# Re-ordered software pipeline of the per-block GNN loop: projections and one-hot node matrices built one block earlier, with PE, DVE, ACT and Pool schedules rewoven

A Trainium2 kernel in raw Bass, reviewed for correctness before it was run.

## The reference

~~~python
import numpy as np
import jax
import jax.numpy as jnp
def _softmax(x, axis=-1):
    return jax.nn.softmax(x, axis=axis)
def _gelu(x):
    return jax.nn.gelu(x, approximate=True)
def _silu(x):
    return jax.nn.silu(x)
def _sigmoid(x):
    return jax.nn.sigmoid(x)
def _layernorm(x, axis=-1, eps=1e-05):
    m = jnp.mean(x, axis=axis, keepdims=True)
    v = jnp.var(x, axis=axis, keepdims=True)
    return (x - m) / jnp.sqrt(v + eps)
def _scatter_add(tgt, idx, src, axis=0):
    return tgt.at[idx].add(src)
def _segment_sum(src, seg, n):
    return jax.ops.segment_sum(src, seg, n)
kernel_name = 'mk_gnn_preln_d1_gnn_r8_42dbf4'
def setup_inputs(seed: int=0):
    np.random.seed(seed)
    _w = jnp.asarray
    def _rec_inputs():
        import jax
        import jax.numpy as jnp
        _gk = jax.random.key(seed)
        x = -0.0003713 + 1 * jax.random.normal(jax.random.fold_in(_gk, 1), (12500, 128), jnp.float32)
        src = jax.random.randint(jax.random.fold_in(_gk, 2), (200000,), 0, 12500, jnp.int32)
        dst = jax.random.randint(jax.random.fold_in(_gk, 3), (200000,), 0, 12500, jnp.int32)
        _o = jnp.argsort(dst, stable=True)
        src = src[_o]
        dst = dst[_o]
        edge_weight = jax.random.uniform(jax.random.fold_in(_gk, 12), (200000,), jnp.float32, 0.0, 0.999999)
        return (x, src, dst, edge_weight)
    x, src, dst, edge_weight = _rec_inputs()
    def _L0_gnn_setup():
        import jax
        import jax.numpy as jnp
        import numpy as np
        N = 12500
        D = 128
        M = 200000
        TOPK = 16
        DECAY_LAMBDA = 1.0
        key = jax.random.key(seed)
        ks = jax.random.split(key, 7)
        scale = 1.0 / np.sqrt(D)
        return {'node_feats': jax.random.normal(ks[0], (N, D), jnp.float32), 'edge_index': jax.random.randint(ks[1], (2, M), 0, N, dtype=jnp.int64), 'edge_dt': jax.random.uniform(ks[2], (M,), jnp.float32), 'W_self': jax.random.normal(ks[3], (D, D), jnp.float32) * scale, 'W_msg': jax.random.normal(ks[4], (D, D), jnp.float32) * scale, 'W_Q': jax.random.normal(ks[5], (D, D), jnp.float32) * scale, 'W_K': jax.random.normal(ks[6], (D, D), jnp.float32) * scale}
    _L0_gnn_all = _L0_gnn_setup()
    _L0_gnn_in = {k: v for k, v in _L0_gnn_all.items() if k in ('W_self', 'W_msg', 'W_Q', 'W_K')}
    del _L0_gnn_all
    return {'x': x, 'src': src, 'dst': dst, 'edge_weight': edge_weight, 'L0_gnn_W_self': _L0_gnn_in['W_self'], 'L0_gnn_W_msg': _L0_gnn_in['W_msg'], 'L0_gnn_W_Q': _L0_gnn_in['W_Q'], 'L0_gnn_W_K': _L0_gnn_in['W_K']}
def reference(x, src, dst, edge_weight, L0_gnn_W_self, L0_gnn_W_msg, L0_gnn_W_Q, L0_gnn_W_K):
    import jax
    import jax.numpy as jnp
    def _L0_gnn_ref(node_feats, edge_index, edge_dt, W_self, W_msg, W_Q, W_K):
        import jax
        import jax.numpy as jnp
        import numpy as np
        N = 12500
        D = 128
        M = 200000
        TOPK = 16
        DECAY_LAMBDA = 1.0
        n, d = node_feats.shape
        src, dst = (edge_index[0], edge_index[1])
        Qv = node_feats @ W_Q.T
        Ku = node_feats @ W_K.T
        score = jnp.einsum('md,md->m', Qv[dst], Ku[src]) * (1.0 / np.sqrt(d))
        score = score * jnp.exp(-DECAY_LAMBDA * edge_dt)
        order = jnp.lexsort((-score, dst))
        dst_s = dst[order]
        src_s = src[order]
        score_s = score[order]
        seg_start = jnp.searchsorted(dst_s, dst_s, side='left')
        rank = jnp.arange(dst_s.shape[0]) - seg_start
        keep = rank < TOPK
        neg_inf = jnp.float32(-jnp.inf)
        score_m = jnp.where(keep, score_s, neg_inf)
        seg_max = jax.ops.segment_max(score_m, dst_s, num_segments=n, indices_are_sorted=True)
        w = jnp.where(keep, jnp.exp(score_m - seg_max[dst_s]), 0.0)
        denom = jax.ops.segment_sum(w, dst_s, num_segments=n, indices_are_sorted=True)
        alpha = w / jnp.where(denom[dst_s] > 0, denom[dst_s], 1.0)
        msgs = node_feats[src_s] @ W_msg.T
        agg = jax.ops.segment_sum(alpha[:, None] * msgs, dst_s, num_segments=n, indices_are_sorted=True)
        return jax.nn.relu(node_feats @ W_self.T + agg)
    edge_index = jnp.stack([src, dst])
    h = jnp.maximum(_layernorm(x, axis=-1), 0.0)
    x = x + _L0_gnn_ref(h, edge_index, edge_weight, L0_gnn_W_self, L0_gnn_W_msg, L0_gnn_W_Q, L0_gnn_W_K)
    return x
_drawn_inputs = setup_inputs
def setup_inputs(seed=0):
    import zlib
    import numpy as np
    out = dict(_drawn_inputs(seed))
    spreads = {}
    factors = {}
    for name, (base, spread) in spreads.items():
        noise = np.random.default_rng([zlib.crc32(name.encode()), seed]).standard_normal(out[name].shape)
        drawn = base * np.exp(spread * noise) if base else spread * noise
        out[name] = jnp.asarray(drawn.astype(out[name].dtype))
    for name, factor in factors.items():
        out[name] = (out[name] * factor).astype(out[name].dtype)
    return out
~~~

## The kernel before

This version passed the check below.

Parts that the change does not touch are left out, as marked.

~~~python
import concourse.bass as bass
from concourse import mybir
from contextlib import ExitStack
class Line:
    def __init__(self, sem, names):
        self.sem, self.names = sem, names
        self.done = 0
    def mark(self, ins, b, name):
        at = b * len(self.names) + self.names.index(name)
        assert at == self.done, (b, name, self.done)
        self.done += 1
        ins.then_inc(self.sem, 1)
    def at(self, b, name):
        return b * len(self.names) + self.names.index(name) + 1
    def wait(self, eng, b, name):
        if b >= 0:
            eng.wait_ge(self.sem, self.at(b, name))
def gnn_kernel(nc, x, src, dst, ew, w_self, w_msg, w_q, w_k, out):
    f32, i32, bf16, i16 = mybir.dt.float32, mybir.dt.int32, mybir.dt.bfloat16, mybir.dt.int16
    ALU, ACT, AX = mybir.AluOpType, mybir.ActivationFunctionType, mybir.AxisListType
    N, D, M = 12500, 128, 200000
    NB, B = 125, 100
    T, TP, SLOT = 18, 18, 48
    DW = 3 * SLOT + 2
    CAP = T * 128
    RUN = 1600
    NR = M // RUN
    MP = M + CAP
    ROWS = 98
    SCALE = 1.0 / D ** 0.5
    NEG = -3.0e38
    TAKEN = -3.4e38
    LEAST = -2.0e38
    TINY = 1.0e-30
    EPS = 1e-5
    GG = [4, 4, 4, 2, 4]
    GQ = [4, 4, 4, 4, 2]
    OC = [0, 6, 12, 18]
    RED = [8, 10]
    GP = [5, 5, 4, 4]
    SURE = 16
    PARTS_G = [(0, 4), (4, 8), (8, 12), (12, 16)]
    CH = [16, 16, 16, 14, 14, 12, 10]
    NCH = len(CH)
    C0 = [sum(CH[:c]) for c in range(NCH + 1)]
    RBC = 3
    CP = [4, 4, 4, 4, 4, 4, 3]
    H = nc.dram_tensor("H_table", [N, D], f32, kind="Internal").ap()
    D16 = nc.dram_tensor("D16_table", [1, MP], i16, kind="Internal").ap()
    META = nc.dram_tensor("META_table", [4, MP], f32, kind="Internal").ap()
    ctx = ExitStack()
    with ctx:
        def sb(name, shape, dt=f32):
            return ctx.enter_context(nc.sbuf_tensor(name, shape, dt))
        def pb(name):
            return ctx.enter_context(nc.psum_tensor(name, [128, 512], f32))
        def sem(name):
            return ctx.enter_context(nc.semaphore(name))
# ... lines 59 to 67 left out
        A = sb("A", [128, 128])
# ... lines 69 to 72 left out
        X = sb("X", [128, ROWS, 128])
# ... lines 74 to 101 left out
        MR = [sb(f"MR{q}", [128, 128]) for q in range(2)]
# ... lines 103 to 112 left out
        P = X[:, 26 + 2 * T:26 + 3 * T, :].rearrange("p t d -> p (t d)")
        junk = X[:, 26 + 3 * T:26 + 4 * T, :].rearrange("p t d -> p (t d)")
        OT = [sb(f"OT{q}", [128, T, 128], bf16) for q in range(3)]
        O = [sb(f"O{q}", [128, T * 128], bf16) for q in range(3)]
# ... lines 117 to 137 left out
        DEG = sb("DEG", [128, B])
        CNT = sb("CNT", [128, B])
# ... lines 140 to 149 left out
        V = sb("V", [128, 3])
# ... lines 151 to 162 left out
        FM = sb("FM", [128, 4])
# ... lines 164 to 167 left out
        FE, FOT, FO, GF, DG, FW, FP, UA, EQ, KP, CU = (X[:, k, :] for k in range(11))
        C1, C2 = X[:, 12:14, :].rearrange("p a b -> p (a b)"), X[:, 14:16, :].rearrange("p a b -> p (a b)")
        FC = 16 + 128
# ... lines 171 to 207 left out
        SEL = ["deg", "pen", "Shm", "Sl", "Sm", "m8a", "top", "mr1", "m8b", "thr", "cnt", "rec", "Vh", "Vr", "Vm", "Vl"]
        VM = Line(sem("VM"), [f"s{g}" for g in range(5)] + ["r0", "r1", "sd", "sh", "sr", "sm", "sl", "sw", "D"])
        VW = Line(sem("VW"), SEL + ["we", "dx", "ge", "gr", "w"])
        VF = Line(sem("VF"), ["fin"])
        VA = Line(sem("VA"), ["idx", "dec", "D01"])
        VB = Line(sem("VB"), ["Gr", "Gl"])
        VO = Line(sem("VO"), ["O0", "O1", "O2"])
        PG = Line(sem("PG"), ["Gx0", "Gx1", "Gx2", "Gx3"])
        PX = Line(sem("PX"), ["Gx4"])
        PT = Line(sem("PT"), [f"T{g}" for g in range(5)])
        PM = Line(sem("PM"), ["agg0", "agg1", "agg2", "agg3", "out"])
        PS_ = Line(sem("PSc"), ["Sc"])
        PW = Line(sem("PW"), ["Wx"])
        PA = Line(sem("PA"), ["mT"])
        PB = Line(sem("PB"), ["hT", "G"])
        LP = Line(sem("LP"), ["P2", "P3"])
        AC = Line(sem("AC"), ["cp"])
        AX_ = Line(sem("AX"), ["den"])
        AE = Line(sem("AE"), ["ed"])
        AT = Line(sem("AT"), [f"T{g}" for g in range(5)])
        AU = Line(sem("AU"), ["U"])
        AM = Line(sem("AM"), ["P0", "P1", "P2", "P3"])
        AB = Line(sem("AB"), ["hT", "Gh", "Gm"])
# ... lines 231 to 256 left out
        VS = Once(s_v, vn)
        AS = Once(s_a, ["dec", "d16", "srcf", "A", "WsT", "WmT"] + ["sq0"] + [f"{k}{c - 1 + (k == 'sq')}" for c in range(1, NCH) for k in ("sq", "h")] + [f"h{NCH - 1}"])
        PS = Once(s_p, ["smp", "A", "WsT", "WmT", "last", "rb"])
        IO = Once(s_io, ["iota", "pidx", "boff", "boffp", "thr", "eid", "cmask", "pad", "pad16", "slot"] +
# ... lines 261 to 269 left out
        PARTS = [(0, 112), (112, 127)]
        R_ = slice(0, NB)
# ... lines 272 to 275 left out
        def fetch(e, v):
            for k in (0, 1, 3):
                last = e.dma_start(FM[:, k:k + 1], META[k, bass.ds(v["e0"], 128)].rearrange("(p a) -> p a", a=1),
                                   allow_slow_non_contiguous=True).then_inc(s_fl, 16)
            return last
        SCORES = [
# ... lines 282 to 299 left out
        BEST = [
# ... lines 301 to 305 left out
        MIX = [
# ... lines 307 to 319 left out
        HEAVY = [
            step("SP", lambda e, v: (e.dma_start(hb[0][R_, :], H[bass.ds(v["b"] * NB, NB), :]).then_inc(s_fl, 16),
                                     e.dma_start(xb[0][R_, :], x[bass.ds(v["b"] * NB, NB), :]).then_inc(s_fl, 16)), 2),
            step("DVE", lambda e, v: (e.memset(UA, 0.0), e.memset(C1[:, 0:16], NEG), e.memset(tie[:, 0:1], 0.0),
                                      e.tensor_copy(bcol[:, :], boff[:, bass.ds(v["b"], 1)]))[-1]),
# ... lines 325 to 338 left out
            step("DVE", lambda e, v: e.scalar_tensor_tensor(ob[0][R_, :], pO[R_, :], 0.0, xb[0][R_, :], ALU.max, ALU.add)),
            step("SP", lambda e, v: e.dma_start(out[bass.ds(v["b"] * NB, NB), :], ob[0][R_, :]).then_inc(s_fl, 16), 1),
        ]
        FLAGS = [
# ... lines 343 to 359 left out
        CLOSE = [step("SP", None)]
        def relay(eng, me):
# ... lines 362 to 368 left out
            def walk(steps):
                behind = 0
                for kind, engine, what, dmas in steps:
# ... lines 372 to 378 left out
                    if engine == me:
# ... lines 380 to 388 left out
                        if dmas > 0:
                            eng.reg_add(mine, mine, 16 * dmas)
                            held(s_fl if me == "SP" else s_fg, mine)
                            eng.sem_inc(s_relay, 1)
                        else:
                            ins.then_inc(s_relay, 1)
                    behind += 1
                if behind:
                    eng.reg_add(place, place, behind)
            def general():
                walk(CLOSE)
                held(s_relay, place)
                some = eng.value_load(hint[0:1, B:B + 1], min_val=0, max_val=B)
                with eng.If(some > 0):
                    with eng.Fori(0, B) as b:
                        v["b"] = b
# ... lines 405 to 412 left out
        def _(eng):
            eng.dma_start(rawi[:, 1:], dst2).then_inc(s_dst, 16)
            eng.dma_start(rawi[1:NR, 0:1], dst2[0:NR - 1, RUN - 1:RUN], allow_slow_non_contiguous=True).then_inc(s_dst, 16)
            for c in range(NCH):
                a, z = C0[c], C0[c + 1]
# ... lines 418 to 447 left out
            def spread(b):
                q = b % 2
                VO.wait(eng, b - 2, "O2")
                r = eng.value_load(alrow[0:1, b:b + 1], min_val=0, max_val=M)
                eng.dma_start(dB[q][:, :], D16[0:1, bass.ds(r, CAP)].to_broadcast([128, CAP])).then_inc(s_db[q], 16)
            def load_h(b):
                q = b % 2
                PB.wait(eng, b - 2, "hT")
                eng.dma_start(hb[q][0:NB, :], H[b * NB:(b + 1) * NB, :]).then_inc(s_hb[q], 16)
            def load_x(b):
                q = b % 2
                VF.wait(eng, b - 2, "fin")
                eng.dma_start(xb[q][0:NB, :], x[b * NB:(b + 1) * NB, :]).then_inc(s_xb[q], 16)
            def store(b):
                VF.wait(eng, b, "fin")
                eng.dma_start(out[b * NB:(b + 1) * NB, :], ob[b % 2][0:NB, :]).then_inc(s_st[b % 2], 16)
            for c in range(NCH):
                a, z = C0[c], C0[c + 1]
# ... lines 466 to 507 left out
        def _(eng):
            small = dict(allow_small_or_imprecise_dtypes=True)
            IO.mark(eng.iota(iota[:, :], pattern=[[1, 128]], base=0, channel_multiplier=0, **small), "iota")
            IO.mark(eng.iota(pidx[:, :], pattern=[[0, 1]], base=0, channel_multiplier=1, **small), "pidx")
            IO.mark(eng.iota(boff[:, :], pattern=[[NB, B]], base=0, channel_multiplier=0, **small), "boff")
            IO.mark(eng.iota(boffp[:, :], pattern=[[NB, B]], base=0, channel_multiplier=1, **small), "boffp")
            IO.mark(eng.iota(thr[:, :], pattern=[[0, 1]], base=0, channel_multiplier=NB, **small), "thr")
            IO.mark(eng.iota(eid, pattern=[[1, RUN]], base=0, channel_multiplier=RUN, **small), "eid")
            IO.mark(eng.iota(cmask[:, :], pattern=[[-1, NR]], base=0, channel_multiplier=1, **small), "cmask")
            VS.wait(eng, "wini")
            eng.indirect_dma_start(out=wrun, out_offset=None, in_=dst2,
                                   in_offset=bass.IndirectOffsetOnAxis(ap=wini[:, 0:1], axis=0)).then_inc(s_run, 16)
            IO.mark(eng.iota(pad[:, :], pattern=[[0, CAP]], base=0, channel_multiplier=-1, **small), "pad")
# ... lines 521 to 523 left out
            for c in range(NCH):
# ... lines 525 to 529 left out
                rows = X[:, C0[c]:C0[c] + CP[c], :]
                IO.mark(eng.tensor_scalar(rows, rows, 0.0, None, ALU.max), f"h{c}")
            VS.wait(eng, "cp")
            VS.wait(eng, "zero")
            eng.wait_ge(s_ht, 16 * nht)
            def gather(b, t, landed):
                q = b % 4
                return eng.indirect_dma_start(
                    out=Et[q][:, t * 128:(t + 1) * 128], out_offset=None, in_=H,
                    in_offset=bass.IndirectOffsetOnAxis(ap=idx[b % 3][:, t:t + 1], axis=0)).then_inc(landed, 16)
            total = eng.alloc_register("total")
# ... lines 541 to 543 left out
                r1 = eng.value_load(alrow[0:1, b + 1:b + 2], min_val=0, max_val=M)
                return eng.snap(r1 - r0, min_val=0, max_val=M)
            n = edges_of(0)
            for b in range(B):
                VA.wait(eng, b, "idx")
                PM.wait(eng, b - 4, "agg3")
                if b == 2:
                    VS.wait(eng, "zero2")
                AC.wait(eng, b - 4, "cp")
                for k, (t0, t1) in enumerate(PARTS_G):
                    for t in range(max(t0, 1 if b else 0), t1 - 1):
                        gather(b, t, s_gp[k])
                    gather(b, t1 - 1, s_gl[k] if k < 3 else s_g[0])
                    if k == 0 and b > 0:
                        eng.wait_ge(s_g[0], total)
                        eng.sem_inc(s_er, 1)
                    if k < 3:
                        eng.wait_ge(s_gp[k], first_three(b, k))
                eng.reg_add(total, total, 16)
                for t in range(SURE, T):
                    with eng.If(n > (t - 1) * 128):
                        gather(b, t, s_g[0])
                        eng.reg_add(total, total, 16)
                if b + 1 < B:
                    n = edges_of(b + 1)
                eng.wait_ge(s_gp[3], first_three(b, 3))
            eng.wait_ge(s_g[0], total)
            eng.sem_inc(s_er, 1)
            walk, general = relay(eng, "Pool")
# ... lines 573 to 575 left out
        def _(eng):
# ... lines 577 to 584 left out
            IO.wait(eng, "pidx")
            VS.mark(eng.tensor_scalar(ident[:, :], iota[:, :], pidx[:, 0:1], None, ALU.is_equal), "ident")
            VS.mark(eng.tensor_scalar(identb[:, :], iota[:, :], pidx[:, 0:1], None, ALU.is_equal), "identb")
            eng.memset(MR[0][:, :], 0.0)
            VS.mark(eng.memset(MR[1][:, :], 0.0), "mr0")
# ... lines 590 to 604 left out
            VS.wait(eng, "winr")
            VS.mark(eng.tensor_scalar(rb[:, :], win[:, :], float(RUN), None, ALU.mult), "win")
            VS.mark(eng.tensor_copy(wini[:, :], win[:, :]), "wini")
            PS.wait(eng, "last")
# ... lines 609 to 611 left out
            VS.wait(eng, "carry")
            VS.mark(eng.tensor_scalar(stt[:, :], stt[:, :], carry[:, 0:1], None, ALU.max), "stt")
            def stats(c):
                a, z = C0[c], C0[c + 1]
# ... lines 616 to 623 left out
                VS.wait(eng, f"dif{c}")
                VS.mark(eng.tensor_scalar(mean[:, a:z], mean[:, a:z], 0.5, None, ALU.mult), f"mean{c}")
                VS.mark(eng.tensor_tensor(dif[:, a:z], dif[:, a:z], dif[:, a:z], ALU.mult), f"sq{c}")
                VS.mark(eng.tensor_tensor(var[:, a:z], st6[:, a:z, 2], st6[:, a:z, 5], ALU.add), f"m2{c}")
# ... lines 628 to 635 left out
            for c in range(NCH + 1):
# ... lines 637 to 647 left out
                if c == RBC + 1:
# ... lines 649 to 651 left out
                    VS.wait(eng, "rbrow")
                    VS.mark(eng.tensor_scalar(alrow[:, :], rbrow[:, :], -128, None, ALU.bitwise_and), "al")
                    VS.wait(eng, "al")
                    VS.mark(eng.tensor_copy(alf[:, :], alrow[:, :]), "alf")
                    VS.mark(eng.tensor_tensor(cprow[:, 1:B + 1], alrow[:, 1:B + 1], alrow[:, 0:B], ALU.subtract), "step")
                    VS.wait(eng, "step")
                    VS.mark(eng.tensor_scalar(cprow[:, 1:B + 1], cprow[:, 1:B + 1], (T - 1) * 128, None, ALU.min), "cp")
            R = slice(0, NB)
            def own(line, b, name, ins):
                line.mark(ins, b, name)
                line.wait(eng, b, name)
            def prep_meta(b):
                q = b % 3
                PA.wait(eng, b, "mT")
                yield VA.mark(eng.tensor_copy(idx[q][:, :], pA[:, 0:TP]), b, "idx")
                yield VA.mark(eng.tensor_copy(dec_[q][:, :], pA[:, 96:96 + TP]), b, "dec")
                yield VA.mark(eng.tensor_tensor(D01[q][:, :, :], iota[:, 0:SLOT].unsqueeze(1).to_broadcast([128, T, SLOT]),
                                                pA[:, 64:64 + TP].unsqueeze(2).to_broadcast([128, T, SLOT]),
                                                ALU.is_equal), b, "D01")
            def rest_of_g(b):
                AB.wait(eng, b, "Gh")
                yield VB.mark(eng.tensor_tensor(Gr[R, :], pB[R, :], G3[b % 2][R, 0, :], ALU.subtract), b, "Gr")
                AB.wait(eng, b, "Gm")
                yield VB.mark(eng.tensor_tensor(G3[b % 2][R, 2, :], Gr[R, :], G3[b % 2][R, 1, :], ALU.subtract), b, "Gl")
            def nodes_of(b):
                q = b % 2
                eng.wait_ge(s_db[q], 16 * (b // 2 + 1))
                PW.wait(eng, b - 3, "Wx")
                for k in range(3):
                    yield VO.mark(eng.tensor_scalar(O[b % 3][:, OC[k] * 128:OC[k + 1] * 128], dB[q][:, OC[k] * 128:OC[k + 1] * 128],
                                                    boffp[:, b:b + 1], None, ALU.is_equal), b, f"O{k}")
            def finish(b):
                q = b % 2
                PM.wait(eng, b, "out")
                eng.wait_ge(s_xb[q], 16 * (b // 2 + 1))
                if b >= 2:
                    eng.wait_ge(s_st[q], 16 * (b // 2))
                yield VF.mark(eng.scalar_tensor_tensor(ob[q][R, :], pO[R, :], 0.0, xb[q][R, :], ALU.max, ALU.add), b, "fin")
            def scores(b):
                for g in range(5):
                    if g < 3:
                        eng.wait_ge(s_gp[g], first_three(b, g))
                        eng.wait_ge(s_gl[g], 16 * (b + 1))
                    else:
                        eng.wait_ge(s_er, b + 1)
                    if g < 4:
                        PG.wait(eng, b, f"Gx{g}")
                    else:
                        PX.wait(eng, b, "Gx4")
                    c0, n = g0[g] * 128, GG[g] * 128
                    if g == 3:
                        PS_.wait(eng, b - 1, "Sc")
                    yield VM.mark(eng.tensor_tensor(junk[:, c0:c0 + n], Et[b % 4][:, c0:c0 + n], gx(g)[:, 0:n], ALU.mult), b, f"s{g}")
                t = 0
                for k in range(2):
                    n = RED[k]
                    VM.wait(eng, b, "s1" if k == 0 else "s4")
                    yield VM.mark(eng.tensor_reduce(s[:, t:t + n], junk[:, t * 128:(t + n) * 128].rearrange("p (t d) -> p t d", d=128),
                                                    AX.X, ALU.add), b, f"r{k}")
                    t += n
            def split_scores(b):
                sv = sd[b % 2]
                VM.wait(eng, b, "r1")
                yield VM.mark(eng.tensor_tensor(sv[:, :], s[:, :], dec_[b % 3][:, :], ALU.mult), b, "sd")
                VM.wait(eng, b, "sd")
                yield VM.mark(eng.tensor_copy(s2[:, :, 1], sv[:, :]), b, "sh")
                VM.wait(eng, b, "sh")
                yield VM.mark(eng.tensor_tensor(sr[:, :], sv[:, :], s2[:, :, 1], ALU.subtract), b, "sr")
                VM.wait(eng, b, "sr")
                yield VM.mark(eng.tensor_copy(s2[:, :, 0], sr[:, :]), b, "sm")
                VM.wait(eng, b, "sm")
                yield VM.mark(eng.tensor_tensor(pL, sr[:, :], s2[:, :, 0], ALU.subtract), b, "sl")
                yield VM.mark(eng.tensor_copy(pHM, s2w), b, "sw")
            def spread_scores(b):
                PS_.wait(eng, b - 1, "Sc")
                VM.wait(eng, b, "sw")
                eng.tensor_tensor(DmW[:, :, 0:SLOT], D01[b % 3][:, :, :],
                                  pHM.unsqueeze(2).to_broadcast([128, T, SLOT]), ALU.mult)
                yield
                yield VM.mark(eng.tensor_tensor(Dm[:, :, 2 * SLOT:3 * SLOT], D01[b % 3][:, :, :],
                                                pL.unsqueeze(2).to_broadcast([128, T, SLOT]), ALU.mult), b, "D")
            def choose(b):
                def sel(name, ins):
                    VW.mark(ins, b, name)
                def after(name):
                    VW.wait(eng, b, name)
                PS_.wait(eng, b, "Sc")
                yield sel("deg", eng.tensor_copy(DEG[R, b:b + 1], pS[R, 3 * SLOT:3 * SLOT + 1]))
# ... lines 740 to 749 left out
                after("m8a")
                yield sel("top", eng.tensor_scalar(V[R, 0:1], v8[R, 0:1], -1.0, None, ALU.mult))
                yield sel("mr1", eng.match_replace(S2[R, :], v8[R, 0:8], Sm[R, :], TAKEN))
                after("mr1")
# ... lines 754 to 768 left out
                yield sel("Vl", eng.tensor_tensor(V3[R, 2, :], Vr[R, :], V3[R, 1, :], ALU.subtract))
            def weights(b):
                eng.wait_ge(PW.sem, PW.at(b, "Wx"))
                yield VW.mark(eng.tensor_reduce(we[:, :, :], pW.rearrange("p t i v -> p t v i"), AX.X, ALU.add), b, "we")
                VW.wait(eng, b, "we")
                yield VW.mark(eng.tensor_tensor(dx[:, :], sd[b % 2][:, :], we[:, :, 0], ALU.add), b, "dx")
                yield VW.mark(eng.tensor_tensor(ge[:, :], sd[b % 2][:, :], we[:, :, 1], ALU.is_ge), b, "ge")
                VW.wait(eng, b, "ge")
                yield VW.mark(eng.tensor_tensor(gr[:, :], ge[:, :], we[:, :, 2], ALU.mult), b, "gr")
                eng.wait_ge(AE.sem, AE.at(b, "ed"))
                AM.wait(eng, b - 1, "P3")
                VW.wait(eng, b, "gr")
                yield VW.mark(eng.tensor_tensor(w[:, :], gr[:, :], ed[:, :], ALU.mult), b, "w")
            def run(*parts):
                parts = list(parts)
                while parts:
                    parts = [p for p in parts if next(p, "end") != "end"]
            def then(*parts):
                for p in parts:
                    yield from p
            def some(b, part):
                return part(b) if 0 <= b < B else iter(())
            run(prep_meta(0))
            run(prep_meta(1))
            run(rest_of_g(0), nodes_of(0))
            eng.wait_ge(s_ht, 16 * nht)
            eng.memset(Et[2][:, 16 * 128:], 0.0)
            VS.mark(eng.memset(Et[3][:, 16 * 128:], 0.0), "zero2")
            walk, general = relay(eng, "DVE")
            for b in range(B + 2):
                picks = some(b - 1, choose)
                for _ in range(4 if b == B - 1 else 0):
                    next(picks)
                if b < B:
                    AC.wait(eng, b - 1, "cp")
                run(then(some(b, scores), some(b, split_scores)), picks, some(b + 2, prep_meta),
                    some(b + 1, nodes_of), some(b + 1, rest_of_g))
                run(some(b - 1, weights), some(b, spread_scores))
                if b == B:
                    eng.sem_inc(s_relay, 1)
                    walk(FLAGS[:2])
                    c = b - 1
                    VW.wait(eng, c, "w")
                    for g in (2, 3):
                        for t in range(p0[g], p0[g] + GP[g]):
                            last = eng.tensor_scalar(weighted(c)[:, t * 128:t * 128 + NB], OT[c % 3][:, t, 0:NB], w[:, t:t + 1], None, ALU.mult)
                        LP.mark(last, 0, f"P{g}")
                    run(some(b - 2, finish))
                    walk(FLAGS[2:])
                else:
                    run(some(b - 2, finish))
            general()
        @block.scalar
        def _(eng):
            VS.wait(eng, "mr0")
            eng.wait_ge(s_ew, 16)
            AS.mark(eng.activation(dec, ewt[:, :], ACT.Exp, bias=zc[0:NR, :], scale=-1.0), "dec")
            VS.wait(eng, "rawd")
            AS.mark(eng.activation(dst16[:, :], rawd[:, 1:], ACT.Copy), "d16")
            eng.wait_ge(s_src, 16)
            AS.mark(eng.activation(srcf, srci, ACT.Copy), "srcf")
            PS.wait(eng, "A")
            AS.mark(eng.activation(A[:, :], pB, ACT.Copy, scale=SCALE), "A")
            PS.wait(eng, "WmT")
            AS.mark(eng.activation(WsT[:, :], pA, ACT.Copy), "WsT")
            AS.mark(eng.activation(WmT[:, :], pT[:, 0:128], ACT.Copy), "WmT")
            for c in range(NCH + 1):
                if c < NCH:
# ... lines 837 to 839 left out
                if c > 0:
                    VS.wait(eng, f"nmr{c - 1}")
                    for r in range(C0[c - 1] + CP[c - 1], C0[c]):
                        last = eng.activation(X[:, r, :], X[:, r, :], ACT.Relu, bias=nmr[:, r:r + 1], scale=rstd[:, r:r + 1])
                    AS.mark(last, f"h{c - 1}")
            def turn(b):
                PM.wait(eng, b - 4, "out")
                eng.wait_ge(PB.sem, PB.at(b, "hT"))
                AB.mark(eng.activation(hT[b % 4][:, 0:NB], pC[:, 0:NB], ACT.Copy), b, "hT")
            def split(b):
                q = b % 2
                eng.wait_ge(PB.sem, PB.at(b, "G"))
                PG.wait(eng, b - 2, "Gx3")
                PX.wait(eng, b - 2, "Gx4")
                AB.mark(eng.activation(G3[q][0:NB, 0, :], pB[0:NB, :], ACT.Copy), b, "Gh")
                VB.wait(eng, b, "Gr")
                AB.mark(eng.activation(G3[q][0:NB, 1, :], Gr[0:NB, :], ACT.Copy), b, "Gm")
            def turned_nodes(b, g):
                eng.wait_ge(PT.sem, PT.at(b, f"T{g}"))
                AT.mark(eng.activation(OT[b % 3][:, q0[g]:q0[g] + GQ[g], :].rearrange("p t n -> p (t n)"),
                                       pT[:, 0:GQ[g] * 128], ACT.Copy), b, f"T{g}")
            def share(b):
                eng.wait_ge(s_er, b)
                PM.wait(eng, b - 4, "agg3")
                at = eng.value_load(cprow[0:1, b:b + 1], min_val=0, max_val=(T - 1) * 128)
                AC.mark(eng.activation(Et[b % 4][:, 0:128], Et[(b - 1) % 4][:, bass.ds(at, 128)], ACT.Copy), b - 1, "cp")
            VS.wait(eng, "cp")
            def mixed(b):
                PM.wait(eng, b, "agg3")
                AU.mark(eng.activation(Us[:, 0:NB], pU[:, 0:NB], ACT.Copy), b, "U")
            def best(b):
                eng.wait_ge(VW.sem, VW.at(b, "m8b"))
                AX_.mark(eng.activation(ex[0:NB, 0:16], v8[0:NB, :], ACT.Exp, bias=V[0:NB, 0:1], accum_out=den[0:NB, :]), b, "den")
            def above(b):
                eng.wait_ge(VW.sem, VW.at(b, "dx"))
                AE.mark(eng.activation(ed[:, :], dx[:, :], ACT.Exp), b, "ed")
            def shares_of(c, g):
                for t in range(p0[g], p0[g] + GP[g]):
                    last = eng.activation(weighted(c)[:, t * 128:t * 128 + NB], OT[c % 3][:, t, 0:NB], ACT.Copy, scale=w[:, t:t + 1])
                AM.mark(last, c, f"P{g}")
            turn(0)
            split(0)
            for g in range(5):
                turned_nodes(0, g)
            for b in range(B + 2):
                if 0 <= b - 2 < B:
                    mixed(b - 2)
                if b + 1 < B:
                    turn(b + 1)
                    split(b + 1)
                    share(b + 1)
                c = b - 1
                if 0 <= c < B:
                    best(c)
                    above(c)
                for g in range(3 if b + 1 < B else 0):
                    turned_nodes(b + 1, g)
                if 0 <= c < B:
                    VW.wait(eng, c, "w")
                    if c < B - 1:
                        PM.wait(eng, c - 1, "agg3")
                for g in range(4):
                    if 0 <= c < B and (c < B - 1 or g < 2):
                        shares_of(c, g)
                    if b + 1 < B and g < 2:
                        turned_nodes(b + 1, g + 3)
            walk, general = relay(eng, "ACT")
            walk(FLAGS)
            general()
        @block.tensor
        def _(eng):
            VS.wait(eng, "rawd")
            VS.wait(eng, "ident")
            PS.mark(eng.matmul(pG[0][:, 0:NR], lhsT=rawd[:, 1:2].to_broadcast([NR, 128]), rhs=ident[0:NR, 0:NR],
                               start=True, stop=True), "smp")
            eng.wait_ge(s_w, 64)
            PS.mark(eng.matmul(pB, lhsT=wts[:, 0, :], rhs=wts[:, 1, :], start=True, stop=True), "A")
            PS.mark(eng.transpose(pA, wts[:, 2, :], ident[:, :]), "WsT")
            PS.mark(eng.transpose(pT[:, 0:128], wts[:, 3, :], ident[:, :]), "WmT")
            VS.wait(eng, "scan")
            PS.mark(eng.matmul(pG[1][0:NR, 0:NR], lhsT=stt[:, RUN - 1:RUN].to_broadcast([NR, NR]),
                               rhs=ident[0:NR, 0:NR], start=True, stop=True), "last")
            VS.wait(eng, "rb")
            PS.mark(eng.matmul(pU[0:1, 0:128], lhsT=rb[:, 0:1], rhs=ident[:, :], start=True, stop=True), "rb")
            def prep_a(b):
                q = b % 2
                eng.wait_ge(s_mr[q], 64 * (b // 2 + 1))
                VA.wait(eng, b - 1, "D01")
                PA.mark(eng.transpose(pA, MR[q][:, :], ident[:, :]), b, "mT")
            def turn(b):
                q = b % 2
                eng.wait_ge(s_hb[q], 16 * (b // 2 + 1))
                VB.wait(eng, b - 1, "Gr")
                PB.mark(eng.transpose(pC[:, 0:NB], hb[q][0:NB, :], ident[0:NB, 0:NB]), b, "hT")
            def project(b):
                AB.wait(eng, b, "hT")
                PB.mark(eng.matmul(pB[0:NB, :], lhsT=hT[b % 4][:, 0:NB], rhs=A[:, :], start=True, stop=True), b, "G")
            def expand(b, g):
                for k in range(GG[g]):
                    t = g0[g] + k
                    for i in range(3):
                        last = eng.matmul(gx(g)[:, k * 128:(k + 1) * 128], lhsT=O[b % 3][0:NB, t * 128:(t + 1) * 128],
                                          rhs=G3[b % 2][0:NB, i, :], start=(i == 0), stop=(i == 2))
                return last
            def turn_nodes(b, g):
                if g == 0:
                    VM.wait(eng, b - 1, "s4")
                else:
                    AT.wait(eng, b, f"T{g - 1}")
                for k in range(GQ[g]):
                    t = q0[g] + k
                    last = eng.matmul(pT[:, k * 128:(k + 1) * 128], lhsT=O[b % 3][0:NB, t * 128:(t + 1) * 128],
                                      rhs=identb[0:NB, :], start=True, stop=True)
                PT.mark(last, b, f"T{g}")
            def nodes(b):
                VO.wait(eng, b, "O2")
                VB.wait(eng, b, "Gl")
                for g in range(5):
                    turn_nodes(b, g)
                    if g < 3:
                        VM.wait(eng, b - 1, f"s{g}")
                        PG.mark(expand(b, g), b, f"Gx{g}")
                AT.wait(eng, b, "T4")
                PX.mark(expand(b, 4), b, "Gx4")
            def nodes_beside_scores(b):
                VM.wait(eng, b - 1, "D")
                PG.mark(expand(b, 3), b, "Gx3")
            def gather_weights(b):
                VW.wait(eng, b, "Vl")
                VW.wait(eng, b - 1, "we")
                for t in range(T):
                    last = eng.matmul(pW[:, t, :, :].rearrange("p i v -> p (i v)"), lhsT=O[b % 3][0:NB, t * 128:(t + 1) * 128],
                                      rhs=V3[0:NB, :, :].rearrange("p i v -> p (i v)"), start=True, stop=True)
                PW.mark(last, b, "Wx")
            def aggregate(d):
                VF.wait(eng, d - 1, "fin")
                for g in range(4):
                    if d < B - 1 or g < 2:
                        AM.wait(eng, d, f"P{g}")
                    else:
                        LP.wait(eng, 0, f"P{g}")
                    for t in range(p0[g], p0[g] + GP[g]):
                        last = eng.matmul(pU[:, 0:NB], lhsT=Et[d % 4][:, t * 128:(t + 1) * 128], rhs=weighted(d)[:, t * 128:t * 128 + NB],
                                          start=(t == 0), stop=(t == T - 1))
                    PM.mark(last, d, f"agg{g}")
            def scatter_scores(b):
                VM.wait(eng, b, "D")
                for t in range(T):
                    last = eng.matmul(pS[:, 0:3 * SLOT + 1], lhsT=OT[b % 3][:, t, :], rhs=Dm[:, t, 0:3 * SLOT + 1], start=(t == 0), stop=(t == T - 1))
                PS_.mark(last, b, "Sc")
            AS.wait(eng, "WmT")
            VS.wait(eng, "rbf")
            prep_a(0)
            prep_a(1)
            turn(0)
            project(0)
            nodes(0)
            nodes_beside_scores(0)
            walk, general = relay(eng, "PE")
            for b in range(B + 2):
                c, d = b - 1, b - 2
                if b + 2 < B:
                    prep_a(b + 2)
                if b + 1 < B:
                    turn(b + 1)
                    project(b + 1)
                if d >= 0:
                    AU.wait(eng, d, "U")
                    eng.matmul(pO[0:NB, :], lhsT=hT[d % 4][:, 0:NB], rhs=WsT[:, :], start=True, stop=False)
                    PM.mark(eng.matmul(pO[0:NB, :], lhsT=Us[:, 0:NB], rhs=WmT[:, :], start=False, stop=True), d, "out")
                if 0 <= c < B:
                    gather_weights(c)
                if b + 1 < B:
                    nodes(b + 1)
                if b < B:
                    AT.wait(eng, b, "T4")
                    VM.wait(eng, b, "D")
                    if b + 1 < B:
                        nodes_beside_scores(b + 1)
                    scatter_scores(b)
                if b == B:
                    walk(FLAGS)
                if 0 <= c < B:
                    aggregate(c)
            general()
_INS = ["x", "src", "dst", "edge_weight", "L0_gnn_W_self", "L0_gnn_W_msg", "L0_gnn_W_Q", "L0_gnn_W_K"]
def kernel(**inputs):
    import numpy as _np
    import concourse.bacc as _bacc
    from concourse import mybir as _mybir
    from concourse.bass_utils import run_bass_kernel_spmd as _run
    nc = _bacc.Bacc("TRN2", target_bir_lowering=False, num_devices=1)
    arrays, args = {}, []
    for name in _INS:
        a = _np.ascontiguousarray(inputs[name])
        arrays[f"in_{name}"] = a
        args.append(nc.dram_tensor(f"in_{name}", a.shape, _mybir.dt.from_np(a.dtype), kind="ExternalInput").ap())
    args.append(nc.dram_tensor("out_0", (12500, 128), _mybir.dt.float32, kind="ExternalOutput").ap())
# ... lines 1038 to 1041 left out
~~~

## The change

The change moves the query projection (`turn`, `project`, the three-way split of G) and the one-hot matrices `O` one block further ahead, so that PE finds its operands ready when an iteration begins. PE interleaves node transposes and expansions with the projection, the output matmuls and the weight gather, so that ACT's evacuations of `pT` hide behind other matmuls. DVE issues the first three score products before the selection chain and spreads the scores before it forms the weights. Pool signals the end of the previous block's gathers before it issues the last gather of the first group.

~~~diff
--- before.py
+++ after.py
@@ -552,12 +552,12 @@
                 AC.wait(eng, b - 4, "cp")
                 for k, (t0, t1) in enumerate(PARTS_G):
                     for t in range(max(t0, 1 if b else 0), t1 - 1):
                         gather(b, t, s_gp[k])
-                    gather(b, t1 - 1, s_gl[k] if k < 3 else s_g[0])
                     if k == 0 and b > 0:
                         eng.wait_ge(s_g[0], total)
                         eng.sem_inc(s_er, 1)
+                    gather(b, t1 - 1, s_gl[k] if k < 3 else s_g[0])
                     if k < 3:
                         eng.wait_ge(s_gp[k], first_three(b, k))
                 eng.reg_add(total, total, 16)
                 for t in range(SURE, T):
@@ -790,21 +790,25 @@
                 return part(b) if 0 <= b < B else iter(())
             run(prep_meta(0))
             run(prep_meta(1))
             run(rest_of_g(0), nodes_of(0))
+            run(rest_of_g(1), nodes_of(1))
             eng.wait_ge(s_ht, 16 * nht)
             eng.memset(Et[2][:, 16 * 128:], 0.0)
             VS.mark(eng.memset(Et[3][:, 16 * 128:], 0.0), "zero2")
             walk, general = relay(eng, "DVE")
             for b in range(B + 2):
                 picks = some(b - 1, choose)
-                for _ in range(4 if b == B - 1 else 0):
-                    next(picks)
                 if b < B:
                     AC.wait(eng, b - 1, "cp")
-                run(then(some(b, scores), some(b, split_scores)), picks, some(b + 2, prep_meta),
-                    some(b + 1, nodes_of), some(b + 1, rest_of_g))
-                run(some(b - 1, weights), some(b, spread_scores))
+                now = then(some(b, scores), some(b, split_scores))
+                for _ in range(3 if b < B else 0):
+                    next(now)
+                run(now, picks, some(b + 2, prep_meta))
+                run(some(b, spread_scores))
+                later_g = some(b + 2, rest_of_g)
+                next(later_g, None)
+                run(some(b - 1, weights))
                 if b == B:
                     eng.sem_inc(s_relay, 1)
                     walk(FLAGS[:2])
                     c = b - 1
@@ -816,8 +820,10 @@
                     run(some(b - 2, finish))
                     walk(FLAGS[2:])
                 else:
                     run(some(b - 2, finish))
+                run(later_g)
+                run(some(b + 2, nodes_of))
             general()
         @block.scalar
         def _(eng):
             VS.wait(eng, "mr0")
@@ -851,10 +857,11 @@
                 eng.wait_ge(PB.sem, PB.at(b, "G"))
                 PG.wait(eng, b - 2, "Gx3")
                 PX.wait(eng, b - 2, "Gx4")
                 AB.mark(eng.activation(G3[q][0:NB, 0, :], pB[0:NB, :], ACT.Copy), b, "Gh")
+            def split_rest(b):
                 VB.wait(eng, b, "Gr")
-                AB.mark(eng.activation(G3[q][0:NB, 1, :], Gr[0:NB, :], ACT.Copy), b, "Gm")
+                AB.mark(eng.activation(G3[b % 2][0:NB, 1, :], Gr[0:NB, :], ACT.Copy), b, "Gm")
             def turned_nodes(b, g):
                 eng.wait_ge(PT.sem, PT.at(b, f"T{g}"))
                 AT.mark(eng.activation(OT[b % 3][:, q0[g]:q0[g] + GQ[g], :].rearrange("p t n -> p (t n)"),
                                        pT[:, 0:GQ[g] * 128], ACT.Copy), b, f"T{g}")
@@ -876,34 +883,43 @@
             def shares_of(c, g):
                 for t in range(p0[g], p0[g] + GP[g]):
                     last = eng.activation(weighted(c)[:, t * 128:t * 128 + NB], OT[c % 3][:, t, 0:NB], ACT.Copy, scale=w[:, t:t + 1])
                 AM.mark(last, c, f"P{g}")
-            turn(0)
-            split(0)
+            for b in range(2):
+                turn(b)
+                split(b)
+                split_rest(b)
             for g in range(5):
                 turned_nodes(0, g)
             for b in range(B + 2):
+                c = b - 1
                 if 0 <= b - 2 < B:
                     mixed(b - 2)
+                if b + 2 < B:
+                    turn(b + 2)
                 if b + 1 < B:
-                    turn(b + 1)
-                    split(b + 1)
+                    turned_nodes(b + 1, 0)
+                if b + 2 < B:
+                    split(b + 2)
+                if b + 1 < B:
                     share(b + 1)
-                c = b - 1
+                    turned_nodes(b + 1, 1)
+                    turned_nodes(b + 1, 2)
                 if 0 <= c < B:
                     best(c)
+                if b + 1 < B:
+                    turned_nodes(b + 1, 3)
+                    turned_nodes(b + 1, 4)
+                if b + 2 < B:
+                    split_rest(b + 2)
+                if 0 <= c < B:
                     above(c)
-                for g in range(3 if b + 1 < B else 0):
-                    turned_nodes(b + 1, g)
-                if 0 <= c < B:
                     VW.wait(eng, c, "w")
                     if c < B - 1:
                         PM.wait(eng, c - 1, "agg3")
                 for g in range(4):
                     if 0 <= c < B and (c < B - 1 or g < 2):
                         shares_of(c, g)
-                    if b + 1 < B and g < 2:
-                        turned_nodes(b + 1, g + 3)
             walk, general = relay(eng, "ACT")
             walk(FLAGS)
             general()
         @block.tensor
@@ -950,21 +966,12 @@
                     t = q0[g] + k
                     last = eng.matmul(pT[:, k * 128:(k + 1) * 128], lhsT=O[b % 3][0:NB, t * 128:(t + 1) * 128],
                                       rhs=identb[0:NB, :], start=True, stop=True)
                 PT.mark(last, b, f"T{g}")
-            def nodes(b):
-                VO.wait(eng, b, "O2")
-                VB.wait(eng, b, "Gl")
-                for g in range(5):
-                    turn_nodes(b, g)
-                    if g < 3:
-                        VM.wait(eng, b - 1, f"s{g}")
-                        PG.mark(expand(b, g), b, f"Gx{g}")
-                AT.wait(eng, b, "T4")
-                PX.mark(expand(b, 4), b, "Gx4")
-            def nodes_beside_scores(b):
-                VM.wait(eng, b - 1, "D")
-                PG.mark(expand(b, 3), b, "Gx3")
+            def output(d):
+                AU.wait(eng, d, "U")
+                eng.matmul(pO[0:NB, :], lhsT=hT[d % 4][:, 0:NB], rhs=WsT[:, :], start=True, stop=False)
+                PM.mark(eng.matmul(pO[0:NB, :], lhsT=Us[:, 0:NB], rhs=WmT[:, :], start=False, stop=True), d, "out")
             def gather_weights(b):
                 VW.wait(eng, b, "Vl")
                 VW.wait(eng, b - 1, "we")
                 for t in range(T):
@@ -990,34 +997,56 @@
             AS.wait(eng, "WmT")
             VS.wait(eng, "rbf")
             prep_a(0)
             prep_a(1)
-            turn(0)
-            project(0)
-            nodes(0)
-            nodes_beside_scores(0)
+            for b in range(2):
+                turn(b)
+                project(b)
+            VO.wait(eng, 0, "O2")
+            VB.wait(eng, 0, "Gl")
+            for g in range(5):
+                turn_nodes(0, g)
+            for g in range(4):
+                PG.mark(expand(0, g), 0, f"Gx{g}")
+            AT.wait(eng, 0, "T4")
+            PX.mark(expand(0, 4), 0, "Gx4")
+            prep_a(2)
             walk, general = relay(eng, "PE")
             for b in range(B + 2):
                 c, d = b - 1, b - 2
                 if b + 2 < B:
-                    prep_a(b + 2)
+                    turn(b + 2)
                 if b + 1 < B:
-                    turn(b + 1)
-                    project(b + 1)
+                    VO.wait(eng, b + 1, "O2")
+                    turn_nodes(b + 1, 0)
+                    VB.wait(eng, b + 1, "Gl")
+                    PG.mark(expand(b + 1, 0), b + 1, "Gx0")
+                if b + 2 < B:
+                    project(b + 2)
+                if b + 1 < B:
+                    turn_nodes(b + 1, 1)
+                    PG.mark(expand(b + 1, 1), b + 1, "Gx1")
                 if d >= 0:
-                    AU.wait(eng, d, "U")
-                    eng.matmul(pO[0:NB, :], lhsT=hT[d % 4][:, 0:NB], rhs=WsT[:, :], start=True, stop=False)
-                    PM.mark(eng.matmul(pO[0:NB, :], lhsT=Us[:, 0:NB], rhs=WmT[:, :], start=False, stop=True), d, "out")
+                    output(d)
+                if b + 1 < B:
+                    turn_nodes(b + 1, 2)
+                    PG.mark(expand(b + 1, 2), b + 1, "Gx2")
+                    turn_nodes(b + 1, 3)
                 if 0 <= c < B:
                     gather_weights(c)
                 if b + 1 < B:
-                    nodes(b + 1)
+                    turn_nodes(b + 1, 4)
                 if b < B:
-                    AT.wait(eng, b, "T4")
                     VM.wait(eng, b, "D")
                     if b + 1 < B:
-                        nodes_beside_scores(b + 1)
+                        PG.mark(expand(b + 1, 3), b + 1, "Gx3")
                     scatter_scores(b)
+                if b + 3 < B:
+                    VW.wait(eng, c, "we")
+                    prep_a(b + 3)
+                if b + 1 < B:
+                    AT.wait(eng, b + 1, "T4")
+                    PX.mark(expand(b + 1, 4), b + 1, "Gx4")
                 if b == B:
                     walk(FLAGS)
                 if 0 <= c < B:
                     aggregate(c)
~~~

## The check

The check is the build for the chip, then a run in the instruction-level simulator with its race detector on. The run must end, and the outputs must be finite and agree with the reference within bounds. The ways it can end:

A. it passes
B. a data race: two accesses to the same memory (SBUF, PSUM or DRAM) that nothing orders, a PSUM bank conflict among them
C. a semaphore race: a wait that different increments can meet, or an increment or clear that is not ordered with a wait and can change what the wait sees
D. deadlock or hang: instructions wait on each other for ever, whether the build finds the cycle, the simulator stops, or the run times out
E. NaN or inf turns up in an output or on the way
F. wrong values: finite, but they differ from the reference by more than the check allows
G. a read of memory that was never written or still holds another tile's data, or an access out of bounds
H. the build refuses the kernel: no space, an operand or instruction that the hardware rules do not allow, or a check of the builder such as low-precision accumulation
I. the chip stops the program with an error

## The review, before the run

**Order of marks.** `Line.mark` asserts program order at build.
- PE emits mT(0), mT(1), mT(2), then mT(b+3); Gx0 to Gx3 and T0 to T4 stay in order. PM runs agg0..agg3(c), out(c), agg0(c+1).
- ACT emits hT, Gh, Gm per block, with `split_rest` after `split`. DVE emits Gr, Gl per block.
- No assertion trips.

**PSUM.** The bank declarations are left out, so the sharing is inferred from the waits.
- pB/pC: `turn(b+2)` waits for Gr(b+1), which follows Gh(b+1). `project` waits for hT. Safe.
- pT/gx(4): `turn_nodes(b+1,0)` waits for s4(b), and `expand(b+1,4)` waits for T4(b+1). Safe.
- pG0..2: the dropped waits on s0..s2 are covered by s4(b), a later mark on the same line.
- pS/gx(3): `expand(b+1,3)` waits for D(b). DVE emits D(b) after all of `choose(b-1)`. s3 waits for Sc(b-1). Safe.
- pA/pW: `prep_a(b+3)` now waits for we(b-1). D01(b+2) precedes Vl(b-1) in DVE order, so the pW write is ordered too.
- pU/pO: `aggregate` waits for fin, and `output` waits for U. Safe.

**SBUF rings.**
- `O[(b+2)%3]` is rewritten after Wx(b-1).
- `G3[(b+2)%2]` is rewritten after Gx3(b) and Gx4(b).
- `Gr` is reused only after Gm, through Gl.
- The three-deep `OT`, `idx` and `D01` rings keep their earlier order.

**Pool.** Moving the last gather of group 0 below the `s_g[0]` wait changes no count, because that gather increments `s_gl[0]`. Safe.

**hT ring: the place that deserves the least trust.** `hT` has four buffers, and ACT's `turn` is unchanged: `PM.wait(eng, b - 4, "out")`.

- Before the change, ACT called `turn(b+1)` in iteration b and so waited for out(b-3). PE had issued that one iteration earlier.
- Now ACT calls `turn(b + 2)` in iteration b and waits for out(b-2). PE issues out(b-2) in the same iteration b, through `output(d)`.
- On PE, `project(b + 2)` comes before `output(d)`, and it begins with `AB.wait(eng, b, "hT")`, which here means hT(b+2).

Numbers for b = 2, the first trip where the wait is active:
- ACT runs `mixed(0)`, then `turn(4)`, which waits for PM ≥ PM.at(0,"out") = 5. After `aggregate(0)` PM stands at 4.
- PE issues the transpose in `turn(4)`, T0(3) and Gx0(3). Then `project(4)` waits for AB ≥ 4·3+1 = 13.
- AB stands at 12 after blocks 0 to 3. The thirteenth increment is the hT(4) copy that ACT has not issued.
- The fifth PM increment is out(0), behind `project(4)` in PE's in-order stream.

ACT waits for PE's output and PE waits for ACT's copy. No other engine increments PM or AB, so nothing breaks the cycle. Blocks 0 and 1 do not meet it, because `turn(2)` and `turn(3)` use negative blocks and `Line.wait` skips them.

Iterations 0 and 1 otherwise drain. T4(2) waits behind `gather_weights(0)`, but ACT runs `best(0)` first. `above(0)` follows `split_rest(3)`, whose Gr(3) DVE issues before `weights(0)`. The SP loop is not shown. It must issue `load_h(4)` before it waits on fin(0), but the cycle exists even with every load on time.

Putting `output(d)` before `project(b + 2)` would clear the cycle, since U(0) is marked before `turn(4)`. A fifth `hT` buffer with a wait on block b-5 would also clear it.

**Numerics.** The arithmetic is unchanged: the same splits, sums and masks.

Chances: A 2%, B 2%, C 1%, D 93%, E 0.5%, F 0.5%, G 0.5%, H 0.5%, I 0%.

Forecast: D.

## The result

The version failed with a data race.

~~~text
RaceCondition: Single-core race (core 0)
WRITE(Gr) without proper synchronization with prior op READ(Gr) which is DVE instruction #194, but this WRITE is only synchronized with DVE instructions through #192.
Prior Instruction I-14510 : DVE TensorTensor wait:S[AB]>=3 out=[dt.bfloat16@G30_set+256:[[384, 125], [1, 128]]] in=[dt.float32@Gr_set:[[128, 125], [1, 128]], dt.bfloat16@G30_set+128:[[384, 125], [1, 128]]] op=AluOpType.subtract  update:S[VB]++1
Current Instruction I-14514 : DVE TensorTensor wait:S[AB]>=5 out=[dt.float32@Gr_set:[[128, 125], [1, 128]]] in=[dt.float32@pBC_set:[[512, 125], [1, 128]], dt.bfloat16@G31_set:[[384, 125], [1, 128]]] op=AluOpType.subtract  update:S[VB]++1
~~~

## The repair

A later version passed the same check. Against the failing version:

~~~diff
--- before.py
+++ after.py
@@ -99,19 +99,19 @@
         alrow = sb("alrow", [1, 128], i32)
         alf = sb("alf", [1, 128])
         cprow = sb("cprow", [1, 128], i32)
         MR = [sb(f"MR{q}", [128, 128]) for q in range(2)]
         dec_ = [sb(f"dec{q}", [128, TP]) for q in range(3)]
         idx = [sb(f"idx{q}", [128, TP], i32) for q in range(3)]
         dB = [a[:, 0:T * 64].bitcast(i16) for a in (rawt, ewtt)]
         hb = [sb(f"hb{q}", [128, 128]) for q in range(2)]
         xb = [sb(f"xb{q}", [128, 128]) for q in range(2)]
-        hT = [sb(f"hT{q}", [128, 128]) for q in range(4)]
+        hT = [sb(f"hT{q}", [128, 128]) for q in range(5)]
         G3 = [sb(f"G3{q}", [128, 3, 128], bf16) for q in range(2)]
         Gr = sb("Gr", [128, 128])
         Et = [sb(f"E{q}", [128, T * 128]) for q in range(2)] + [
             X[:, a:a + T, :].rearrange("p t d -> p (t d)") for a in (26, 26 + T)]
         P = X[:, 26 + 2 * T:26 + 3 * T, :].rearrange("p t d -> p (t d)")
         junk = X[:, 26 + 3 * T:26 + 4 * T, :].rearrange("p t d -> p (t d)")
         OT = [sb(f"OT{q}", [128, T, 128], bf16) for q in range(3)]
         O = [sb(f"O{q}", [128, T * 128], bf16) for q in range(3)]
         D01 = [sb(f"D01{q}", [128, T, SLOT], bf16) for q in range(3)]
@@ -664,18 +664,19 @@
                 q = b % 3
                 PA.wait(eng, b, "mT")
                 yield VA.mark(eng.tensor_copy(idx[q][:, :], pA[:, 0:TP]), b, "idx")
                 yield VA.mark(eng.tensor_copy(dec_[q][:, :], pA[:, 96:96 + TP]), b, "dec")
                 yield VA.mark(eng.tensor_tensor(D01[q][:, :, :], iota[:, 0:SLOT].unsqueeze(1).to_broadcast([128, T, SLOT]),
                                                 pA[:, 64:64 + TP].unsqueeze(2).to_broadcast([128, T, SLOT]),
                                                 ALU.is_equal), b, "D01")
             def rest_of_g(b):
                 AB.wait(eng, b, "Gh")
+                VB.wait(eng, b - 1, "Gl")
                 yield VB.mark(eng.tensor_tensor(Gr[R, :], pB[R, :], G3[b % 2][R, 0, :], ALU.subtract), b, "Gr")
                 AB.wait(eng, b, "Gm")
                 yield VB.mark(eng.tensor_tensor(G3[b % 2][R, 2, :], Gr[R, :], G3[b % 2][R, 1, :], ALU.subtract), b, "Gl")
             def nodes_of(b):
                 q = b % 2
                 eng.wait_ge(s_db[q], 16 * (b // 2 + 1))
                 PW.wait(eng, b - 3, "Wx")
                 for k in range(3):
                     yield VO.mark(eng.tensor_scalar(O[b % 3][:, OC[k] * 128:OC[k + 1] * 128], dB[q][:, OC[k] * 128:OC[k + 1] * 128],
@@ -843,21 +844,21 @@
                     a, z = C0[c], C0[c + 1]
                     VS.wait(eng, f"var{c}")
                     AS.mark(eng.activation(rstd[:, a:z], var[:, a:z], ACT.Sqrt, bias=epsc[:, :], scale=1.0 / D), f"sq{c}")
                 if c > 0:
                     VS.wait(eng, f"nmr{c - 1}")
                     for r in range(C0[c - 1] + CP[c - 1], C0[c]):
                         last = eng.activation(X[:, r, :], X[:, r, :], ACT.Relu, bias=nmr[:, r:r + 1], scale=rstd[:, r:r + 1])
                     AS.mark(last, f"h{c - 1}")
             def turn(b):
-                PM.wait(eng, b - 4, "out")
+                PM.wait(eng, b - 5, "out")
                 eng.wait_ge(PB.sem, PB.at(b, "hT"))
-                AB.mark(eng.activation(hT[b % 4][:, 0:NB], pC[:, 0:NB], ACT.Copy), b, "hT")
+                AB.mark(eng.activation(hT[b % 5][:, 0:NB], pC[:, 0:NB], ACT.Copy), b, "hT")
             def split(b):
                 q = b % 2
                 eng.wait_ge(PB.sem, PB.at(b, "G"))
                 PG.wait(eng, b - 2, "Gx3")
                 PX.wait(eng, b - 2, "Gx4")
                 AB.mark(eng.activation(G3[q][0:NB, 0, :], pB[0:NB, :], ACT.Copy), b, "Gh")
             def split_rest(b):
                 VB.wait(eng, b, "Gr")
                 AB.mark(eng.activation(G3[b % 2][0:NB, 1, :], Gr[0:NB, :], ACT.Copy), b, "Gm")
@@ -943,19 +944,19 @@
                 VA.wait(eng, b - 1, "D01")
                 PA.mark(eng.transpose(pA, MR[q][:, :], ident[:, :]), b, "mT")
             def turn(b):
                 q = b % 2
                 eng.wait_ge(s_hb[q], 16 * (b // 2 + 1))
                 VB.wait(eng, b - 1, "Gr")
                 PB.mark(eng.transpose(pC[:, 0:NB], hb[q][0:NB, :], ident[0:NB, 0:NB]), b, "hT")
             def project(b):
                 AB.wait(eng, b, "hT")
-                PB.mark(eng.matmul(pB[0:NB, :], lhsT=hT[b % 4][:, 0:NB], rhs=A[:, :], start=True, stop=True), b, "G")
+                PB.mark(eng.matmul(pB[0:NB, :], lhsT=hT[b % 5][:, 0:NB], rhs=A[:, :], start=True, stop=True), b, "G")
             def expand(b, g):
                 for k in range(GG[g]):
                     t = g0[g] + k
                     for i in range(3):
                         last = eng.matmul(gx(g)[:, k * 128:(k + 1) * 128], lhsT=O[b % 3][0:NB, t * 128:(t + 1) * 128],
                                           rhs=G3[b % 2][0:NB, i, :], start=(i == 0), stop=(i == 2))
                 return last
             def turn_nodes(b, g):
                 if g == 0:
@@ -963,19 +964,19 @@
                 else:
                     AT.wait(eng, b, f"T{g - 1}")
                 for k in range(GQ[g]):
                     t = q0[g] + k
                     last = eng.matmul(pT[:, k * 128:(k + 1) * 128], lhsT=O[b % 3][0:NB, t * 128:(t + 1) * 128],
                                       rhs=identb[0:NB, :], start=True, stop=True)
                 PT.mark(last, b, f"T{g}")
             def output(d):
                 AU.wait(eng, d, "U")
-                eng.matmul(pO[0:NB, :], lhsT=hT[d % 4][:, 0:NB], rhs=WsT[:, :], start=True, stop=False)
+                eng.matmul(pO[0:NB, :], lhsT=hT[d % 5][:, 0:NB], rhs=WsT[:, :], start=True, stop=False)
                 PM.mark(eng.matmul(pO[0:NB, :], lhsT=Us[:, 0:NB], rhs=WmT[:, :], start=False, stop=True), d, "out")
             def gather_weights(b):
                 VW.wait(eng, b, "Vl")
                 VW.wait(eng, b - 1, "we")
                 for t in range(T):
                     last = eng.matmul(pW[:, t, :, :].rearrange("p i v -> p (i v)"), lhsT=O[b % 3][0:NB, t * 128:(t + 1) * 128],
                                       rhs=V3[0:NB, :, :].rearrange("p i v -> p (i v)"), start=True, stop=True)
                 PW.mark(last, b, "Wx")
             def aggregate(d):
~~~

## Which parts matter

Each of these was run through the same check:

- only the part of the repair at lines 673 to 673 (from `yield VB.mark(eng.tensor_tensor(Gr[R, :], pB[R, :], G3[b % 2][R, 0, :]`) of the failing version: deadlocked ("DeadlockException: Deadlock detected! / simulate(): machine quiescent with 45 timeline(s) still parked — deadlock: /   core 0 I-14731: parked on SemWait { wait: SyncWait { sync_type: semaphore, id: 158, ant_name: Some("AX"), wait_mode: sem_ge_imm, wait_value: Some(2), wait_reg: None }, receive_overhead_ns: 7 }")
- only the part of the repair at lines 852 to 854 (from `PM.wait(eng, b - 4, "out")`) of the failing version: was refused by the build ("IndexError: list index out of range /   line 1067, in kernel: gnn_kernel(nc, *args) /   line 827, in gnn_kernel: @block.scalar")
- only the part of the repair at lines 952 to 952 (from `PB.mark(eng.matmul(pB[0:NB, :], lhsT=hT[b % 4][:, 0:NB], rhs=A[:, :], `) of the failing version: was refused by the build ("IndexError: list index out of range /   line 1067, in kernel: gnn_kernel(nc, *args) /   line 925, in gnn_kernel: @block.tensor")
- only the part of the repair at lines 972 to 972 (from `eng.matmul(pO[0:NB, :], lhsT=hT[d % 4][:, 0:NB], rhs=WsT[:, :], start=`) of the failing version: was refused by the build ("IndexError: list index out of range /   line 1067, in kernel: gnn_kernel(nc, *args) /   line 925, in gnn_kernel: @block.tensor")
- the repair without its part at lines 108 to 108 (from `hT = [sb(f"hT{q}", [128, 128]) for q in range(4)]`) of the failing version: was refused by the build ("IndexError: list index out of range /   line 1068, in kernel: gnn_kernel(nc, *args) /   line 828, in gnn_kernel: @block.scalar")
- the repair without its part at lines 852 to 854 (from `PM.wait(eng, b - 4, "out")`) of the failing version: deadlocked ("DeadlockException: Deadlock detected! / simulate(): machine quiescent with 45 timeline(s) still parked — deadlock: /   core 0 I-14731: parked on SemWait { wait: SyncWait { sync_type: semaphore, id: 158, ant_name: Some("AX"), wait_mode: sem_ge_imm, wait_value: Some(2), wait_reg: None }, receive_overhead_ns: 7 }")

## Why

**The race.** `Gr` is a single buffer, `Gr = sb("Gr", [128, 128])`. `rest_of_g(b)` writes it in the `Gr` step and reads it in the `Gl` step. The line that exposes the fault is the new prologue line `run(rest_of_g(1), nodes_of(1))`, together with the new PE prologue.

- The prior instruction waits for `S[AB]>=3`. With `AB` = hT, Gh, Gm, that is Gm(0), so it is Gl(0), writing `G3[0]`.
- The current one waits for `S[AB]>=5`. That is 1·3+1+1, which is Gh(1), so it is Gr(1), reading `G31`.

`run` alternates its parts, so DVE issues Gr(0), O0(0), Gl(0), O1(0), O2(0), Gr(1). The message's #192 and #194 fit Gr(0) and Gl(0).

Gr(1)'s only wait is `AB.wait(eng, b, "Gh")`, so the question is what Gh(1) proves about DVE:
- ACT's `split(1)` waits for G(1).
- PE's `turn(1)`, ahead of `project(1)`, waits for `VB.wait(eng, b - 1, "Gr")`, which is VB ≥ 1.
- ACT's `split_rest(0)` also waits only for Gr(0).

Nothing carries VB ≥ 2, which is Gl(0). Program order on DVE does not count for the detector.

**Why it was ordered before.** Formerly PE ran `nodes(0)`, with its wait for Gl(0), before `turn(1)` and `project(1)`. G(1) therefore carried Gl(0) to ACT and back to DVE. The new PE prologue runs `turn` and `project` for both blocks before `VB.wait(eng, 0, "Gl")`. From block 2 on the order exists: in trip b PE passes `VB.wait(eng, b + 1, "Gl")` before `project(b + 2)`. By this reading only block 1 is exposed.

**Repair of the race.** `VB.wait(eng, b - 1, "Gl")` makes DVE wait for VB ≥ 2 before Gr(1). It orders the read before the write, so it is a cure. It cannot block, because Gl(b-1) is earlier on DVE, and `Line.wait` skips block -1. With only this line the run no longer reported the race and deadlocked instead.

**The second fault.** In trip 2, ACT issues `mixed(0)` and then `turn(4)`, which waits for out(0), PM ≥ 5. In the same trip PE issues `turn(4)`, T0(3), Gx0(3), `project(4)`, and only later `output(0)`. `project(4)` waits for hT(4), AB ≥ 13, which ACT has not issued.

The deadlock message names only a wait for `AX` ≥ 2. That is den(1), which ACT's `best(1)` marks after `turn(4)` in trip 2, so the message fits this cycle. The other parked timelines are not printed.

`PM.wait(eng, b - 5, "out")` waits for out(b-3) in trip b, which PE issued in trip b-1, so the cycle is gone. Without this part the repair deadlocks with the same message.

The fifth `hT` buffer and the `b % 5` indices make that wait lawful, since blocks b-2 to b+2 are live together. Each part with a `b % 5` index, taken alone, ends in `IndexError`, and so does the repair without the fifth buffer; the fifth buffer alone was not run. The `hT` parts have nothing to do with the race.

**Not settled.** The full repair without the `Gl` wait was not run. A PE wait for Gl(0) before `project(1)` might also order the buffer; not run.

## On a chip

No harm from this race is shown on a chip. The code places O1(0) and O2(0) between Gl(0)'s read and Gr(1)'s write, and the Trainium skill, "VectorE: DVE Perf Modes", measures stale data only for same-engine reads after writes, gone with one intervening DVE op; a write after a read is not measured there. The separate wait cycle over `hT` follows from the code's own semaphores and would hang a chip too; neither was run on one.

## The review in hindsight

The review found a real fault but forecast D, and the result is B. The run with only line 673 repaired deadlocks, with a message that fits the cycle worked out at b = 2. The fifth buffer with a wait on block b-5, which the review proposed, is in the later repair.

The step that failed is "`Gr` is reused only after Gm, through Gl." Gl(0) waits for Gm(0), but no wait makes Gr(1) come after Gl(0). DVE program order was taken as ordering. In other printed places the kernel makes DVE wait on its own marks, as in `VM.wait(eng, b, "sd")`.

The review does not trace the new line `run(rest_of_g(1), nodes_of(1))`. Tracing it back would have shown it: Gr(1) ← Gh(1) ← G(1) ← `turn(1)`, whose wait on DVE is `VB.wait(eng, b - 1, "Gr")`. The wait for Gl(0) now stands after both `project` calls on PE. The prologue also comes before trip 2, so the race is met before the deadlock.

## What to carry to other kernels

When a pipeline is deepened, trace the prologue by itself, because an ordering that the steady loop gets through another engine's waits may not exist there. For each single buffer reused on one engine, name the wait that proves the last read complete; the race detector did not accept program order on one engine. When one fault has been found, keep looking at code that runs earlier, since a fault met earlier in the run may be reported first. When a producer moves one block ahead, recount its ring depth and reuse wait against the consumer's place in the other engine's stream.
